# A change to a kernel

A Trainium2 kernel in raw Bass. Each change is traced through the code before it is run; then its result is given, and at the end why.

## The inputs

From the reference program:

~~~python
kernel_name = 'mk_seq_postln_d1_jaxref_r4_af8b33'
~~~

The reference program's inputs, by name, type and shape:

~~~text
L0_attn_x: float32 [8, 1024, 256]
L0_attn_Wq1: float32 [256, 256]
L0_attn_Wq2: float32 [256, 256]
L0_attn_Wk1: float32 [256, 256]
L0_attn_Wk2: float32 [256, 256]
L0_attn_Wv: float32 [512, 256]
L0_attn_Wc: float32 [256, 512]
L0_attn_gn_w: float32 [32]
L0_attn_gn_b: float32 [32]
L0_attn_gamma: float32 [32]
L0_attn_lq1: float32 [16, 1, 1]
L0_attn_lk1: float32 [16, 1, 1]
L0_attn_lq2: float32 [16, 1, 1]
L0_attn_lk2: float32 [16, 1, 1]
L0_ffn_wqkv: float32 [2, 256, 1536]
L0_ffn_q_scale: float32 [2, 64]
L0_ffn_k_scale: float32 [2, 64]
L0_ffn_wo: float32 [2, 512, 256]
L0_ffn_ln_g: float32 [2, 256]
L0_ffn_ln_b: float32 [2, 256]
L0_ffn_w1: float32 [2, 256, 1364]
L0_ffn_b1: float32 [2, 1364]
L0_ffn_w2: float32 [2, 682, 256]
L0_ffn_b2: float32 [2, 256]
~~~

## The kernel

This version passes the check below. Parts that the changes do not touch are left out, as marked.

~~~python
import math
from contextlib import ExitStack
# ... lines 3 to 8 stand in the diff
AX_X = mybir.AxisListType.X
P = 128
EPS = 1e-5
NEG = -3.0e38
START = 64
HEADS = 16
HS = 16
VC = 2 * HS
LAMBDA_INIT = 0.8 - 0.6 * math.exp(-0.3 * (12 - 1))
SCALE = 1.0 / math.sqrt(HS)
Q_PARTS = (0, 0, 0, 1, 1, 2)
K_PARTS = (0, 1, 2, 0, 1, 0)
KDIM = HS * len(Q_PARTS)
KALL = KDIM + 2
UNROLL = 4
LAYERS = 2
LHEADS = 8
LD = 64
WIN = 8
HID = 682
HB = 6
HLAST = HID - (HB - 1) * P
HPAIR = 64 + HLAST
NORM_SHIFT = 10
def done(n):
    return n + START
def sent(n):
    return 16 * n + START
# ... lines 37 to 45 left out
    for half in range(2):
# ... lines 47 to 61 left out
    b, h = divmod(g, HEADS)
    if h == 0 and b:
        return "qk", b, 14 + e
    if 1 <= h <= 2 and b:
        return "out", b - 1, 2 * (h - 1) + e
    if h == 3 and b:
        return "mean", b - 1, e
    if h == 4 and b:
        return "var", b - 1, e
    if 5 <= h <= 8 and b + 1 < nb:
        return "qk", b + 1, 2 * (h - 5) + e
    if 9 <= h <= 12 and b + 1 < nb:
        return "v", b + 1, 2 * (h - 9) + e
    if h >= 13 and b + 1 < nb:
        return "qk", b + 1, 8 + 2 * (h - 13) + e
    return None, 0, 0
def fbank(m, use):
    return 2 if (m + use) % 2 else 7
V_USE = (0, 5, 12, 18)
def score_cols(hp, n):
    return slice(hp % 2 * 256, hp % 2 * 256 + n)
TAIL_BANK = (7, 2, 2, 7)
TAIL_MEAN = (7, 2)
TAIL_VAR = (2, 7)
def half_of(W):
    return W // 4 - 1
def program(nc, d, nb):
# ... lines 89 to 101 stand in the diff
            return s
        counters = []
        ps = ctx.enter_context(nc.psum_tensor("ps", [P, 8, 512], F32))
        psb = ps[:, :, :].bitcast(BF16)
        ones = sb("ones", [P, VC], F32)
        mean_w = sb("mean_w", [P, P], F32)
        eps_c = sb("eps_c", [P, 1], F32)
        identf = sb("identf", [P, P], F32)
        base_ab = top[0]
        wqk = sb("wqk", [P, 2, 4, 2, P], F32)
        wv = sb("wv", [P, 2, 512], F32)
        lam_in = sb("lam_in", [P, 4, HEADS], F32)
        lam_t = sb("lam_t", [P, 2, HEADS], F32)
        part = sb("part", [P, 3, 4, 2, 1024], BF16)
        base_qk = top[0]
        qt = sb("qt", [P, UNROLL, 2, 1024], BF16)
        kt = sb("kt", [P, UNROLL, 2, 1024], BF16)
        pt = sb("pt", [P, 2, 2, 1024], F32)
        base_late = top[0]
        ident_b = sb("ident_b", [P, P], BF16)
        causal = sb("causal", [P, 512], BF16)
        wc = sb("wc", [P, 4, 256], F32)
        gnp = sb("gnp", [P, 3], F32)
        gsc = sb("gsc", [P, 2], F32)
        nlam = sb("nlam", [P, HEADS, VC], F32)
        xt = sb("xt", [P, 2, 2, 1024], F32)
        rest = sb("rest", [P, 2, 512], F32)
# ... lines 129 to 145 left out
        gl = sb("gl", [P, 4], F32)
        ga = sb("ga", [P, 4], F32)
        gb = sb("gb", [P, 4], F32)
        assert top[0] <= nc.sbuf_top, top[0]
        def probs(kb):
            return pt6 if kb == 6 else pt[:, kb % 2, :, :]
        def first(kb):
            return 6 * P if kb == 6 else 0
        top[0] = base_ab
        window = sb("window", [P, 2, 256], F32)
        wqkv0 = sb("wqkv0", [P, 2, 1536], F32)
        tabs = [sb(f"tab{l}", [P, WIN, 4, LD], F32) for l in range(LAYERS)]
        scl = sb("scl", [P, LAYERS, 4, LD], F32)
        xs = sb("xs", [P, 2, 1025], F32)
        sqw = sb("sqw", [P, 1024], F32)
        ra = sb("ra", [P, 2, LHEADS, LD], F32)
        rr = sb("rr", [P, 2, LHEADS, LD], F32)
        rn = sb("rn", [P, 2 * LHEADS], F32)
        lnn = sb("lnn", [P, 2 * LHEADS], F32)
        rn2 = sb("rn2", [P, 2 * LHEADS], F32)
        nt = sb("nt", [P, 2 * LHEADS], F32)
        qp = sb("qp", [P, 4, P], F32)
        kp = sb("kp", [P, 4, 2, P], F32)
        mxw = sb("mxw", [P, 4, 2], F32)
        sumw = sb("sumw", [P, 4, 2], F32)
        assert top[0] <= base_qk, top[0]
        top[0] = base_qk
# ... lines 173 to 179 stand in the diff
        assert top[0] <= base_late, top[0]
        top[0] = base_late
# ... lines 182 to 187 stand in the diff
        b1 = sb("b1", [P, 2 * HB - 1], F32)
        b2 = sb("b2", [P, 2], F32)
        xm = sb("xm", [P, 2, 1025], F32)
        gb_ = sb("gates", [P, HB, 512], F32)
        glast = sb("glast", [HLAST, 512], F32)
        hh = sb("hh", [P, HB, 512], F32)
        xo = sb("xo", [P, 2, 512], F32)
        xf = sb("xf", [P, 2, 512], F32)
        bothf = sb("bothf", [P, 2, 512], F32)
        sqx = sb("sqx", [P, 2, 512], F32)
        rlx = sb("rlx", [P, 512], F32)
        assert top[0] <= nc.sbuf_top, top[0]
        const_ready = sem("const_ready")
        w_ready = sem("w_ready")
        x_ready = [sem(f"x_ready{i}") for i in range(4)]
        ident_ready = sem("ident_ready")
        lam_ready = sem("lam_ready")
        proj_full = sem("proj_full")
        high_done = sem("high_done")
        rest_done = sem("rest_done")
        mid_done = sem("mid_done")
        low_done = sem("low_done")
        v_done = sem("v_done")
        op_ready = [sem(f"op_ready{u}") for u in range(UNROLL)]
        max_full = sem("max_full")
        max_free = sem("max_free")
        mc_done = sem("mc_done")
# ... lines 215 to 247 left out
        wo_ready = sem("wo_ready")
        lnp_ready = sem("lnp_ready")
        w1_ready = sem("w1_ready")
        b1_ready = sem("b1_ready")
        w2_ready = sem("w2_ready")
        b2_ready = sem("b2_ready")
        tab_ready = sem("tab_ready")
        k2_ready = sem("k2_ready")
        tab_done = sem("tab_done")
        edge_ready = sem("edge_ready")
        xs_ready = [sem(f"xs_ready{h}") for h in range(2)]
        qk_full = sem("qk_full")
        v_full = sem("v_full")
        vt_done = sem("vt_done")
        sqw_done = sem("sqw_done")
        ssq_done = sem("ssq_done")
        ssc_done = sem("ssc_done")
        lnq_done = sem("lnq_done")
        rn_done = sem("rn_done")
        nt_done = sem("nt_done")
        ra_done = sem("ra_done")
        rsum_done = sem("rsum_done")
        rot_done = sem("rot_done")
        s_full = sem("s_full")
        s_read = sem("s_read")
        e_done = sem("e_done")
        rc_done = sem("rc_done")
        p_ready = sem("p_ready")
# ... lines 276 to 282 stand in the diff
        ssum_done = sem("ssum_done")
        fm_full = sem("fm_full")
        fc_done = sem("fc_done")
        fs_done = sem("fs_done")
        fv_full = sem("fv_full")
        fl_done = sem("fl_done")
        fr_done = sem("fr_done")
        fn_done = sem("fn_done")
        hn_done = sem("hn_done")
        g_full = sem("g_full")
        gv_done = sem("gv_done")
        a_full = sem("a_full")
        ge_done = sem("ge_done")
        hh_done = sem("hh_done")
        w2_full = sem("w2_full")
        xo_done = sem("xo_done")
        storedb = [sem(f"storedb{h}") for h in range(2)]
        xf_ready = sem("xf_ready")
        xf_sum = sem("xf_sum")
        xfc_sum = sem("xfc_sum")
        lm_full = sem("lm_full")
        lc_done = sem("lc_done")
        lq_done = sem("lq_done")
        lqc_sum = sem("lqc_sum")
        lvar_full = sem("lvar_full")
        ll_done = sem("ll_done")
        lr_done = sem("lr_done")
        last_done = sem("last_done")
# ... lines 311 to 315 left out
        LAST = ITER * WIN
# ... lines 317 to 320 left out
        def _(sp):
# ... lines 322 to 327 left out
            def load_x(b):
                for half in range(2):
                    if b >= 2:
                        sp.wait_ge(z_done, done((b - 2) * 4 + 2 * half + 2))
                    cols = slice(half * 512, half * 512 + 512)
                    sp.dma_start(xt[:, b % 2, :, cols], d["x"][b, :, :, cols].rearrange("c p t -> p c t")).then_inc(x_ready[b % 2 * 2 + half], 16)
            def store_x(b):
                for half in range(2):
                    cols = slice(half * 512, half * 512 + 512)
                    sp.wait_ge(norm_done, done(b * 2 + half + 1))
                    sp.dma_start(d["sx"][b, :, :, cols].rearrange("c p t -> p c t"), z[:, :, cols]).then_inc(stored[half], 16)
# ... lines 339 to 354 left out
            def values_out(g):
# ... lines 356 to 361 left out
                rows = slice(VC * (h % 4), VC * (h % 4 + 1))
                sp.dma_start(ya[rows, h // 4, :], wy[64:96, h % 2, :]).then_inc(y_ready[h % 2], 16)
                sp.dma_start(yb[rows, :], wy[96:128, h % 2, :]).then_inc(y_ready[h % 2], 16)
            def fill(tile, name, l, signal):
                axes = " ".join("ijkm"[:len(tile.shape) - 1])
                sizes = {x: n for x, n in zip("jkm", tile.shape[2:])}
                sp.dma_start(tile[:], d[name][l].rearrange(f"p ({axes}) -> p {axes}", **sizes)).then_inc(signal, 16)
            def load(lb, half):
                if lb:
                    sp.wait_ge(v_full, done((lb - 1) * WIN + (5, 8)[half]))
                    sp.wait_ge(xm_done, done((2 * (lb - 1) + half) * 2 + 2))
                if lb >= nb:
                    sp.wait_ge(storedb[half], sent(lb - nb + 1))
                sp.dma_start(xs[:, :, 1 + half * 512:513 + half * 512],
                             d["sx"][lb, :, :, half * 512:half * 512 + 512].rearrange("c p t -> p c t")).then_inc(xs_ready[half], 16)
            def load_second_phase():
                for u in range(UNROLL):
                    sp.wait_ge(op_ready[u], sent(12 * ALL // UNROLL))
                for half in range(2):
                    sp.wait_ge(stored[half], sent(1))
# ... lines 382 to 409 left out
            for half in range(2):
                sp.wait_ge(stored[half], sent(nb))
            def load_first(m):
                n = m - FIRST
                b, half = divmod(n, 2)
                if n:
                    sp.wait_ge(storedf, sent(n))
# ... lines 417 to 436 left out
            fill(wo, "wo", 0, wo_ready)
# ... lines 438 to 443 left out
            for lb in range(ITER):
                if lb:
                    load(lb, 1)
                if lb == nb:
                    sp.wait_ge(wo_full, done(lb * 4))
                    fill(wo, "wo", 1, wo_ready)
# ... lines 450 to 464 left out
            sp.wait_ge(storedf, sent(HALVES - FIRST))
        @block.tensor
        def _(pe):
            pe.wait_ge(w_ready, sent(TENSORS_A))
# ... lines 469 to 485 left out
            def project_qk(b, k, bank, kcs):
                c, n, half = k // 8, k % 8 // 2, k % 2
                if kcs[0] == 0:
                    pe.wait_ge(x_ready[b % 2 * 2 + half], sent(b // 2 + 1))
# ... lines 490 to 494 left out
            def project_v(b, n, bank, blocks):
                j, t = n // 2, n % 2
                if blocks[0] == 0:
                    pe.wait_ge(x_ready[b % 2 * 2 + t], sent(b // 2 + 1))
# ... lines 499 to 504 left out
            def project_out(b, n, bank, fs):
                oc, half = n % 2, n // 2
                for f in fs:
                    pe.wait_ge(yn_done, done(b * 4 + f + 1))
                    mmi = in_columns(bank, 0, 512, wc[:, f, oc * P:(oc + 1) * P],
# ... lines 510 to 548 left out
            def piece(g, k, slot):
                r, c0, w, _ = PIECES[k % 12]
                u, i = g % UNROLL, k // 12
                if k == 0:
                    pe.wait_ge(op_ready[u], sent((g - u) * 3 + 12))
# ... lines 554 to 562 left out
            def scores(g, kb, i):
                u = g % UNROLL
                if kb == 0:
                    if g:
                        extra_read(g - 1, i)
                    if i == 0:
                        pe.wait_ge(mrow_ready, sent(2 * g + 2))
# ... lines 570 to 666 left out
            def tail_out(n, f):
                b, oc, half = nb - 1, n % 2, n // 2
# ... lines 669 to 675 left out
                mmi = pe.matmul(ps[:, TAIL_BANK[n], :], wc[:, f, oc * P:(oc + 1) * P],
# ... lines 677 to 692 left out
            def project(W, n, bank, kc):
                w, l = W % WIN, W // (nb * WIN)
                at = w * P + 1 - kc
                return pe.matmul(ps[:, bank, :], xs[:, kc, at:at + P], wqkv[l][:, kc, n * 512:n * 512 + 512],
                                 start=kc == 0, stop=kc == 1)
            def queries(W, kc):
                if W >= LAST:
                    return
                lb, w = divmod(W, WIN)
                if kc == 0:
                    if w % 4 == 0:
                        pe.wait_ge(xs_ready[w // 4], sent(lb + 1))
                    if W % (nb * WIN) == 0:
                        pe.wait_ge(wq_ready[lb // nb], sent(1))
# ... lines 707 to 714 left out
            def values(W, kc):
                m, c = half_of(W), W % 4
# ... lines 717 to 734 left out
                mmi = project(W, 2, fbank(m, V_USE[c]), kc)
# ... lines 736 to 754 left out
            def scores(W, hp):
# ... lines 756 to 763 left out
                n = P if W % WIN == 0 else 256
                for q in range(2):
                    rows = slice(64 * q, 64 * q + 64)
                    pe.matmul(ps[:, 4 + q, score_cols(hp, n)], qp[rows, hp, :],
                              kp[rows, hp, :, :].rearrange("p a k -> p (a k)")[:, 0:n], start=True, stop=True).then_inc(s_full, 1)
            def transpose_p(W, hp):
                pe.wait_ge(p_ready, done(W * 4 + hp + 1))
                pe.wait_ge(t_read, done(W * 6 + 2 + hp))
                for q in range(2):
                    for a in range(1 if W % WIN == 0 else 2):
                        mmi = pe.transpose(ps[:, 3, (2 * q + a) * P:(2 * q + a + 1) * P],
                                           sm[:, hp, q, a * P:(a + 1) * P], identf[:])
                mmi.then_inc(t_full, 1)
            def weigh(W, hp):
                n = 1 if W % WIN == 0 else 2
                if hp == 0:
                    pe.wait_ge(vt_done, done(W + 1))
                    pe.wait_ge(o_read, done(W))
                    n_last = half_of(W) - 1 - FIRST
                    if n_last >= 0 and W % 4 == 1:
                        pe.wait_ge(lc_done, done(n_last + 1))
                    if n_last >= 0 and W % 4 == 2:
                        pe.wait_ge(ll_done, done(n_last + 1))
                pe.wait_ge(t_read, done(W * 6 + 3 + hp))
                for a in range(n):
                    for q in range(2):
                        mmi = pe.matmul(ps[64 * q:64 * q + 64, 6, hp * P:(hp + 1) * P],
                                        vt[:, a, (2 * hp + q) * LD:(2 * hp + q + 1) * LD],
                                        ptw[:, hp, 2 * q + a, :], start=a == 0, stop=a == n - 1)
                mmi.then_inc(o_full, 1)
            def attention_out(m, oc, fs, beside):
                if m < 0:
                    for f in fs:
# ... lines 797 to 803 stand in the diff
                if oc == 1 and fs[0] == 0:
                    if beside:
# ... lines 806 to 815 stand in the diff
                if m < 0:
                    for c in range(2):
                        tail_mean(0, c)
                    return
                pe.wait_ge(xsum_done, done(m + 1))
                pe.matmul(ps[:, fbank(m, 3), :], mean_w[:], both[:, 0, :], start=True, stop=True).then_inc(fm_full, 1)
            def variance(m):
                if m < 0:
                    for c in range(2):
                        tail_variance(0, c)
                    return
                pe.wait_ge(ssum_done, done(m + 1))
                pe.matmul(ps[:, fbank(m, 4), :], mean_w[:], both[:, 1, :], start=True, stop=True).then_inc(fv_full, 1)
            def final_mean(m, W):
                n = m - FIRST
                if n < 0:
                    return
                pe.wait_ge(xfc_sum, done(n + 1))
                pe.wait_ge(o_read, done(W))
                pe.matmul(ps[:, 6, :], mean_w[:], bothf[:, 0, :], start=True, stop=True).then_inc(lm_full, 1)
            def final_variance(m, W):
                n = m - FIRST
                if n < 0:
                    return
                pe.wait_ge(lqc_sum, done(n + 1))
                pe.wait_ge(o_read, done(W))
                pe.wait_ge(lc_done, done(n + 1))
                pe.matmul(ps[:, 6, :], mean_w[:], bothf[:, 1, :], start=True, stop=True).then_inc(lvar_full, 1)
            def gate(m, j, beside, kcs=(0, 1)):
# ... lines 845 to 853 left out
                elif j == 0:
                    pe.wait_ge(w1_ready, sent(m // (2 * nb) + 1))
# ... lines 856 to 863 left out
                for kc in kcs:
                    if j < HB - 1:
                        mmi = pe.matmul(ps[:, fbank(m, 6 + j), :], w1[:, kc, j, :], cn[:, kc, :], start=kc == 0, stop=kc == 1)
                    else:
                        mmi = pe.matmul(ps[0:HPAIR, fbank(m, 6 + j), :], w1[:, kc, 2 * HB - 2, 0:HPAIR], cn[:, kc, :],
# ... lines 869 to 871 left out
            def hidden(m, j, beside, kcs=(0, 1)):
# ... lines 873 to 886 left out
                for kc in kcs:
                    mmi = pe.matmul(ps[:, fbank(m, 13 + j), :], w1[:, kc, HB - 1 + j, :], cn[:, kc, :], start=kc == 0, stop=kc == 1)
                if kcs[-1] == 1:
                    mmi.then_inc(a_full, 1)
            def ffn_out(m, oc, js, beside):
                if m < 0:
                    return
                if oc == 0 and js[0] == 0:
                    pe.wait_ge(w2_ready, sent(m // (2 * nb) + 1))
                    pe.wait_ge(hh_done, done(m * HB + 6))
                if oc == 1 and js[0] == 0 and beside:
                    pe.wait_ge(vt_done, done(4 * m + 8))
                for j in js:
                    rows = slice(0, P if j < HB - 1 else HLAST)
                    mmi = pe.matmul(ps[:, fbank(m, 19 + oc), :], w2[rows, j, oc * P:(oc + 1) * P], hh[rows, j, :],
# ... lines 902 to 904 left out
            def attend(W):
                m, c = half_of(W), W % 4
# ... lines 907 to 1046 left out
            m = half_of(LAST)
            for oc in range(2):
                attention_out(m, oc, range(4), False)
# ... lines 1050 to 1057 left out
            for oc in range(2):
                ffn_out(m, oc, range(HB), False)
# ... lines 1060 to 1062 left out
        def _(act):
            act.wait_ge(w_ready, sent(TENSORS_A))
# ... lines 1065 to 1068 left out
            def high(b, k, bank):
                c, n, half = k // 8, k % 8 // 2, k % 2
                if b and k % 8 == 0:
                    for u in range(UNROLL):
                        last = (b - 1) * HEADS + 8 * c + 4 + u
                        act.wait_ge(op_ready[u], sent((last - u) * 3 + 12))
                act.wait_ge(proj_full, done(b * QKV_SLOTS + (k if k < 8 else k + 8) + 1))
                act.activation(part[:, 0, n, c, half * 512:half * 512 + 512], ps[:, bank, :], ACT.Copy).then_inc(high_done, 1)
            def middle(b, k):
                c, n, half = k // 8, k % 8 // 2, k % 2
                act.wait_ge(rest_done, done(b * 16 + k + 1))
                act.activation(part[:, 1, n, c, half * 512:half * 512 + 512], rest[:, k % 2, :], ACT.Copy).then_inc(mid_done, 1)
            def keep_v(b, n, bank):
# ... lines 1082 to 1085 left out
                act.activation(va[:, group % VGROUPS, 4 * t:4 * t + 4, :],
                               ps[:, bank, :].rearrange("p (k e) -> p k e", e=P), ACT.Copy).then_inc(v_done, 1)
# ... lines 1088 to 1109 left out
            def copy_out(g, half):
# ... lines 1111 to 1113 left out
                act.activation(ev[:, half * 512:half * 512 + 512], ps[:, 4 + half, :], ACT.Copy).then_inc(ev_done, 1)
# ... lines 1115 to 1189 left out
                act.wait_ge(rot_done, done(W))
                act.activation(rn2[:, :], lnn[:, :], ACT.Exp, scale=-0.5).then_inc(rn_done, 1)
            def values(W):
                act.wait_ge(v_full, done(W + 1))
                act.wait_ge(o_full, done(W * 4))
                act.activation(vt[:, W % 2, :], ps[:, fbank(half_of(W), V_USE[W % 4]), :], ACT.Copy).then_inc(vt_done, 1)
            def place_q(W):
                if W >= LAST:
                    return
                act.wait_ge(t_full, done(W * 6 + 1))
                act.activation(qp[:, :, :], ps[:, 3, :].rearrange("p (a k) -> p a k", a=4), ACT.Copy).then_inc(t_read, 1)
            def place_k(W):
                if W >= LAST:
                    return
                act.wait_ge(t_full, done(W * 6 + 2))
                act.activation(kp[:, :, W % 2, :], ps[:, 3, :].rearrange("p (a k) -> p a k", a=4), ACT.Copy).then_inc(t_read, 1)
            def exps(W, hp):
                act.wait_ge(s_read, done(W * 4 + hp + 1))
                n = P if W % WIN == 0 else 256
                for q in range(2):
                    i = act.activation(sm[:, hp, q, 0:n], sm[:, hp, q, 0:n], ACT.Exp, scale=-1.0,
                                       bias=mxw[:, hp, q:q + 1], accum_out=sumw[:, hp, q:q + 1])
                i.then_inc(e_done, 1)
            def place_p(W, hp):
                act.wait_ge(t_full, done(W * 6 + 3 + hp))
                act.wait_ge(o_full, done(W * 4 + hp - 3))
                n = 1 if W % WIN == 0 else 2
# ... lines 1217 to 1222 stand in the diff
                    return
                act.wait_ge(fc_done, done(2 * m + 2))
                act.wait_ge(ssum_done, done(m))
                act.activation(sqf[:, :, :], cn[:, :, :], ACT.Square).then_inc(fs_done, 1)
            def inverse_deviation(m):
                if m < 0:
                    log_variance(nb - 1, 0, TAIL_VAR[0])
                    inverse_deviation_z(nb - 1, 0)
                    return
                act.wait_ge(fv_full, done(m + 1))
                act.wait_ge(fn_done, done(m))
                act.activation(rlf[:, :], ps[:, fbank(m, 4), :], ACT.Ln, bias=eps_c[:, 0:1]).then_inc(fl_done, 1)
                act.wait_ge(fl_done, done(m + 1))
                act.activation(rlf[:, :], rlf[:, :], ACT.Exp, scale=-0.5).then_inc(fr_done, 1)
            def scale_bias(m):
                if m < 0:
                    return
                act.wait_ge(lnp_ready, sent(m // (2 * nb) + 1))
                act.wait_ge(fn_done, done(m + 1))
                for kc in range(2):
                    act.activation(cn[:, kc, :], cn[:, kc, :], ACT.Identity,
                                   scale=lnp[:, 0, kc:kc + 1], bias=lnp[:, 1, kc:kc + 1]).then_inc(hn_done, 1)
            def final_squares(m):
                n = m - FIRST
                if n < 0:
                    return
                act.wait_ge(lc_done, done(n + 1))
# ... lines 1250 to 1258 left out
                act.wait_ge(ll_done, done(n + 1))
                act.activation(rlx[:, :], rlx[:, :], ACT.Exp, scale=-0.5).then_inc(lr_done, 1)
            def gate_out(m, j):
                if m < 0:
                    return
                if j == 0:
                    act.wait_ge(b1_ready, sent(m // (2 * nb) + 1))
                    act.wait_ge(hh_done, done(m * HB))
                act.wait_ge(g_full, done(m * HB + j + 1))
                if j < HB - 1:
                    act.activation(gb_[:, j, :], ps[:, fbank(m, 6 + j), :], ACT.Identity,
                                   bias=b1[:, j:j + 1]).then_inc(gv_done, 1)
                else:
                    act.activation(gb_[0:HPAIR, j, :], ps[0:HPAIR, fbank(m, 6 + j), :], ACT.Identity,
                                   bias=b1[0:HPAIR, 2 * HB - 2:2 * HB - 1]).then_inc(gv_done, 1)
            def gelu_table(m):
                if m >= 0:
                    act.preload_act_table_set("gelu_and_others")
            def gelu(m, j):
                if m < 0:
                    return
                act.wait_ge(gv_done, done(m * HB + j + 1))
                if j < HB - 1:
                    act.activation(gb_[:, j, :], gb_[:, j, :], ACT.Gelu).then_inc(ge_done, 1)
                else:
                    act.activation(glast[:, :], gb_[64:HPAIR, j, :], ACT.Gelu).then_inc(ge_done, 1)
            def exp_table(m):
                if m >= 0:
                    act.preload_act_table_set("natural_log_exp_and_others")
            def attend(W):
                m, c = half_of(W), W % 4
                if c == 0:
                    exps(W, 0)
                    exps(W, 1)
                    place_p(W, 0)
                    exps(W, 2)
                    exps(W, 3)
                    squares(W + 1)
                    values(W)
                    place_p(W, 1)
                    inverse_norms(W + 1)
                    place_p(W, 2)
# ... lines 1301 to 1306 stand in the diff
                    exps(W, 1)
                    inverse_deviation(m)
                    place_p(W, 0)
                    squares(W + 1)
                    scale_bias(m)
                    inverse_norms(W + 1)
                    values(W)
                    place_p(W, 1)
                    exps(W, 2)
                    gate_out(m, 0)
                    gate_out(m, 1)
                    exps(W, 3)
                    place_p(W, 2)
                    gate_out(m, 2)
                    place_p(W, 3)
# ... lines 1322 to 1327 stand in the diff
                    if m < 0:
                        squares_z(nb - 1, 1)
                elif c == 2:
                    exps(W, 0)
                    exps(W, 1)
                    squares(W + 1)
                    final_inverse(m - 1)
                    place_p(W, 0)
                    values(W)
                    inverse_norms(W + 1)
                    gelu_table(m)
                    gelu(m, 0)
                    gelu(m, 1)
                    gelu(m, 2)
                    gelu(m, 3)
                    gelu(m, 4)
                    gelu(m, 5)
                    exp_table(m)
                    exps(W, 2)
                    exps(W, 3)
                    place_p(W, 1)
                    place_p(W, 2)
# ... lines 1350 to 1355 stand in the diff
                else:
                    exps(W, 0)
                    exps(W, 1)
                    exps(W, 2)
                    place_p(W, 0)
                    squares(W + 1)
                    inverse_norms(W + 1)
                    values(W)
                    place_p(W, 1)
                    exps(W, 3)
                    place_p(W, 2)
# ... lines 1367 to 1372 stand in the diff
            place_q(0)
            place_k(0)
            for W in range(LAST):
                attend(W)
            m = half_of(LAST)
            final_squares(m - 1)
            squared_deviations(m)
            final_inverse(m - 1)
            inverse_deviation(m)
            scale_bias(m)
            for j in range(HB):
                gate_out(m, j)
            gelu_table(m)
            for j in range(HB):
                gelu(m, j)
            exp_table(m)
            final_squares(m)
            final_inverse(m)
        @block.vector
        def _(dve):
            dve.memset(mc[:, :, :, :], NEG).then_inc(const_ready, 1)
            dve.memset(kt[96:128, :, :, :], -1.0).then_inc(const_ready, 1)
            dve.wait_ge(w_ready, sent(TENSORS_A))
            dve.tensor_copy(ident_b[:], identf[:]).then_inc(ident_ready, 1)
            dve.tensor_tensor(lam_t[:, :, :], lam_in[:, 0:2, :], lam_in[:, 2:4, :], ALU.mult).then_inc(lam_ready, 1)
            dve.wait_ge(lam_ready, done(2))
            dve.tensor_scalar(lam_t[:, :, :], lam_t[:, :, :], 1.0, None, ALU.add).then_inc(lam_ready, 1)
# ... lines 1400 to 1402 left out
            dve.tensor_tensor(lam_t[:, 0, :], lam_t[:, 1, :], lam_t[:, 0, :], ALU.subtract).then_inc(lam_ready, 1)
# ... lines 1404 to 1411 left out
            def residual(b, k, bank):
# ... lines 1413 to 1418 left out
                dve.tensor_tensor(rest[:, k % 2, :], ps[:, bank, :], part[:, 0, n, c, half * 512:half * 512 + 512],
                                  ALU.subtract).then_inc(rest_done, 1)
            def add_x(b, n, bank):
                oc, cols = n % 2, slice(n // 2 * 512, n // 2 * 512 + 512)
                dve.wait_ge(out_full, done(b * 4 + n + 1))
                if b:
                    dve.wait_ge(stored[n // 2], sent(b))
                dve.tensor_tensor(z[:, oc, cols], ps[:, bank, :], xt[:, b % 2, oc, cols], ALU.add).then_inc(z_done, 1)
            def centre_z(b, half, bank):
                zh = z[:, :, half * 512:half * 512 + 512]
                dve.wait_ge(mean_full, done(b * 2 + half + 1))
                dve.tensor_tensor(zh, zh, ps[:, bank, :].unsqueeze(1).broadcast_to([P, 2, 512]),
                                  ALU.subtract).then_inc(cen_done, 1)
# ... lines 1432 to 1451 left out
            def two_parts(g, slot):
# ... lines 1453 to 1457 left out
                dve.tensor_tensor(nm[:, 1, :, :], mm[:, :, :], nm[:, 0, :, :], ALU.subtract).then_inc(nm_done, 1)
            def copy_maxima(g, slot):
                dve.wait_ge(max_full, done(slot + 1))
                if g:
                    dve.wait_ge(mrow_ready, sent(2 * g))
                dve.tensor_copy(mt[:, :], psb[0:32, bank_of(slot), 0:P]).then_inc(max_free, 1)
            def normalise_head(g):
                dve.wait_ge(rb_done, done(g + 1))
                if g >= 2:
                    dve.wait_ge(y_ready[g % 2], sent(g - g % 2))
                dve.tensor_tensor(wy[64:128, g % 2, :], ev[0:64, :], rb, ALU.mult).then_inc(wy_done, 1)
            def sum_group(J):
                for p in range(2):
                    dve.wait_ge(y_ready[p], sent(4 * J + 4))
# ... lines 1472 to 1478 left out
            def over_time(J):
                j = J % 4
                of = slice(j, j + 1)
# ... lines 1482 to 1545 left out
            dve.wait_ge(tab_ready, sent(2))
            for l in range(LAYERS):
                dve.tensor_tensor(tabs[l][:, :, :, :].rearrange("p w a e -> p w (a e)"),
                                  tabs[1][:, :, :, :].rearrange("p w a e -> p w (a e)"),
                                  scl[:, l, :, :].rearrange("p a e -> p (a e)").unsqueeze(1).broadcast_to([P, WIN, 4 * LD]),
# ... lines 1551 to 1562 left out
            def rotate_own(W):
                if W >= LAST:
                    return
                w, l = W % WIN, W // (nb * WIN)
# ... lines 1567 to 1572 left out
            def rotate_other(W):
                if W >= LAST:
                    return
                w, l = W % WIN, W // (nb * WIN)
# ... lines 1577 to 1580 left out
                    dve.tensor_tensor(rr[:, :, :, lo:lo + 32], src[:, :, :, frm:frm + 32],
                                      t[:, :, 1:2, lo:lo + 32].broadcast_to([P, 2, LHEADS, 32]),
                                      ALU.mult).then_inc(ra_done, 1)
            def combine(W):
                if W >= LAST:
                    return
                flat = lambda t: t[:, :, :, :].rearrange("p a h e -> p (a h e)")
                dve.wait_ge(ra_done, done(W * 3 + 3))
                dve.tensor_tensor(flat(rr), flat(ra), flat(rr), ALU.add).then_inc(rsum_done, 1)
                dve.wait_ge(rsum_done, done(W + 1))
                dve.wait_ge(nt_done, done(W * 4 + 4))
                r3 = rr[:, :, :, :].rearrange("p a h e -> p (a h) e")
                dve.tensor_tensor(r3, r3, nt[:, :].unsqueeze(2).broadcast_to([P, 2 * LHEADS, LD]),
                                  ALU.mult).then_inc(rot_done, 1)
            def largest(W, hp):
                dve.wait_ge(s_full, done((W * 4 + (hp | 1)) * 2 + 2))
                dve.wait_ge(t_full, done(W * 6 - 3 + hp))
                n = P if W % WIN == 0 else 256
                for q in range(2):
                    i = dve.tensor_tensor_reduce(out=sm[:, hp, q, 0:n], in0=ps[:, 4 + q, score_cols(hp, n)],
                                                 in1=window[:, W % 2, 0:n], scale=-1.0, scalar=-NEG,
                                                 op0=ALU.add, op1=ALU.min, accum_out=mxw[:, hp, q:q + 1])
                i.then_inc(s_read, 1)
            def normalise(W, hp):
                dve.wait_ge(e_done, done(W * 4 + hp + 1))
                dve.reciprocal(sumw[:, hp, :], sumw[:, hp, :]).then_inc(rc_done, 1)
                dve.wait_ge(rc_done, done(W * 4 + hp + 1))
                n = P if W % WIN == 0 else 256
# ... lines 1609 to 1617 stand in the diff
                    return
                if m == 0 and oc == 0:
                    dve.wait_ge(edge_ready, done(1))
                at = slice(1 + m % 2 * 512, 513 + m % 2 * 512)
                dve.wait_ge(wo_full, done(2 * m + oc + 1))
                dve.tensor_tensor(xm[:, oc, at], ps[:, fbank(m, 1 + oc), :], xs[:, oc, at], ALU.add).then_inc(xm_done, 1)
            def centre(m):
                if m < 0:
                    centre_z(nb - 1, 0, TAIL_MEAN[0])
                    return
                at = 1 + m % 2 * 512
                dve.wait_ge(xm_done, done(2 * m + 2))
                dve.wait_ge(fm_full, done(m + 1))
                for kc in range(2):
                    dve.tensor_tensor(cn[:, kc, :], xm[:, kc, at - kc:at - kc + 512], ps[:, fbank(m, 3), :],
                                      ALU.subtract).then_inc(fc_done, 1)
            def divide(m):
                if m < 0:
                    divide_z(nb - 1, 0)
                    return
                dve.wait_ge(fr_done, done(m + 1))
                dve.tensor_tensor(cn[:, :, :], cn[:, :, :], rlf[:, :].unsqueeze(1).broadcast_to([P, 2, 512]),
                                  ALU.mult).then_inc(fn_done, 1)
            def final_add(m):
                n = m - FIRST
                if n < 0:
                    return
                dve.wait_ge(xo_done, done(2 * m + 2))
                dve.wait_ge(xf_ready, sent(n + 1))
                dve.tensor_tensor(xf[:, :, :], xo[:, :, :], xf[:, :, :], ALU.add).then_inc(xf_sum, 1)
            def final_centre(m):
# ... lines 1649 to 1652 left out
                dve.tensor_tensor(xf[:, :, :], xf[:, :, :], ps[:, 6, :].unsqueeze(1).broadcast_to([P, 2, 512]),
                                  ALU.subtract).then_inc(lc_done, 1)
# ... lines 1655 to 1661 left out
            def gated(m, j):
# ... lines 1663 to 1667 left out
                if j < HB - 1:
                    dve.wait_ge(a_full, done(m * (HB - 1) + j + 1))
                    dve.scalar_tensor_tensor(hh[:, j, :], ps[:, fbank(m, 13 + j), :], b1[:, HB - 1 + j:HB + j], gb_[:, j, :],
# ... lines 1671 to 1673 left out
            def output(m, oc):
# ... lines 1675 to 1677 left out
                if oc == 0:
                    dve.wait_ge(b2_ready, sent(m // (2 * nb) + 1))
                    if m <= FIRST:
                        dve.wait_ge(storedb[1 - half], sent((m + 1) // 2))
                    else:
                        dve.wait_ge(xf_sum, done(m - FIRST))
                dve.wait_ge(w2_full, done(2 * m + oc + 1))
                dve.scalar_tensor_tensor(xo[:, oc, :], ps[:, fbank(m, 19 + oc), :], b2[:, oc:oc + 1],
                                         xm[:, oc, 1 + half * 512:513 + half * 512], ALU.add, ALU.add).then_inc(xo_done, 1)
            def attend(W):
                m, c = half_of(W), W % 4
# ... lines 1689 to 1778 left out
            m = half_of(LAST)
# ... lines 1780 to 1794 left out
        def _(pool):
# ... lines 1796 to 1806 left out
            def low_parts(b, k):
                c, n, half = k // 8, k % 8 // 2, k % 2
                pool.wait_ge(mid_done, done(b * 16 + k + 1))
                pool.tensor_tensor(part[:, 2, n, c, half * 512:half * 512 + 512], rest[:, k % 2, :],
                                   part[:, 1, n, c, half * 512:half * 512 + 512], ALU.subtract).then_inc(low_done, 1)
# ... lines 1812 to 1829 left out
            def window_step(kb):
                if kb == 1:
                    for u in range(UNROLL):
                        pool.wait_ge(op_ready[u], sent(12 * ALL // UNROLL))
# ... lines 1834 to 1864 left out
                pool.tensor_tensor(nt[:, :], rn2[:, :], rn2[:, :], ALU.mult).then_inc(nt_done, 1)
                pool.wait_ge(nt_done, done(W * 4 + 1))
                pool.tensor_tensor(nt[:, :], nt[:, :], rn[:, :], ALU.mult).then_inc(nt_done, 1)
                pool.wait_ge(nt_done, done(W * 4 + 2))
                pool.tensor_scalar(nt[:, :], nt[:, :], -0.5, 1.5, ALU.mult, ALU.add).then_inc(nt_done, 1)
                pool.wait_ge(nt_done, done(W * 4 + 3))
                pool.tensor_tensor(nt[:, :], nt[:, :], rn2[:, :], ALU.mult).then_inc(nt_done, 1)
            def sum_channels(m):
                at = 1 + m % 2 * 512
                pool.wait_ge(xm_done, done(2 * m + 2))
                pool.wait_ge(fm_full, done(m))
                pool.tensor_tensor(both[:, 0, :], xm[:, 0, at:at + 512], xm[:, 1, at - 1:at + 511], ALU.add).then_inc(xsum_done, 1)
            def sum_squares(m):
                pool.wait_ge(fs_done, done(m + 1))
                pool.wait_ge(fv_full, done(m))
                pool.tensor_tensor(both[:, 1, :], sqf[:, 0, :], sqf[:, 1, :], ALU.add).then_inc(ssum_done, 1)
            def final_channels(m):
                n = m - FIRST
                if n < 0:
                    return
                pool.wait_ge(xf_sum, done(n + 1))
                pool.wait_ge(lm_full, done(n))
                pool.tensor_tensor(bothf[:, 0, :], xf[:, 0, :], xf[:, 1, :], ALU.add).then_inc(xfc_sum, 1)
            def final_sum_squares(m):
                n = m - FIRST
                if n < 0:
                    return
# ... lines 1892 to 1897 stand in the diff
                if W + 1 < LAST:
                    combine(W + 1)
                if W == 3:
# ... lines 1901 to 1906 stand in the diff
                    sum_squares(m)
                if m >= 0 and W % 4 == 1:
                    final_sum_squares(m - 1)
            m = half_of(LAST)
            final_channels(m - 1)
            sum_channels(m)
            final_sum_squares(m - 1)
            sum_squares(m)
            final_channels(m)
            final_sum_squares(m)
def rotary_tables(np):
    f = np.float32
    n = WIN * P
    half = np.arange(0, LD, 2, dtype=f)
    inv = f(1.0) / f(10000.0) ** (half / f(LD))
    t = np.arange(n, dtype=f)
    ang = t[:, None] * inv[None, :]
    base = (half + f(0.4 * LD)) / f(1.4 * LD)
    decay = base[None, :].astype(f) ** ((t - n // 2) / f(64.0))[:, None]
    cos, sin = np.cos(ang), np.sin(ang)
    up = f(2.0 ** NORM_SHIFT)
    rows = [np.concatenate([cos, cos], 1) * np.concatenate([decay, decay], 1) * f(8.0) * up,
            np.concatenate([-sin, sin], 1) * np.concatenate([decay, decay], 1) * f(8.0) * up,
            np.concatenate([cos, cos], 1) / np.concatenate([decay, decay], 1) * up,
            np.concatenate([-sin, sin], 1) / np.concatenate([decay, decay], 1) * up]
    tab = np.stack(rows, 1).astype(f)
    return tab.reshape(WIN, P, 4, LD).transpose(1, 0, 2, 3)
def layouts(inp):
# ... lines 1935 to 1937 left out
    nb = f["attn_x"].shape[0]
# ... lines 1939 to 1947 left out
    flat = lambda a: a.reshape(LAYERS, a.shape[1], -1)
    out["wqkv"] = flat(f["ffn_wqkv"].reshape(LAYERS, 2, P, 1536).transpose(0, 2, 1, 3))
    out["wo"] = flat(f["ffn_wo"].reshape(LAYERS, 4, P, 256).transpose(0, 2, 1, 3))
# ... lines 1951 to 1975 left out
_INS = ["x", "wqk", "wv", "wc", "gnp", "lam", "identf", "wqkv", "wo", "w1", "w2", "b1", "b2", "lnp", "scl", "tabc"]
def kernel(**inputs):
# ... lines 1978 to 1983 left out
    nb = laid["x"].shape[0]
    arrays, d = {}, {}
    for name in _INS:
        a = laid[name]
        arrays[f"in_{name}"] = a
        d[name] = nc.dram_tensor(f"in_{name}", a.shape, _mybir.dt.from_np(a.dtype), kind="ExternalInput").ap()
# ... lines 1990 to 1994 left out
~~~

## The check

Each version is built for the chip and then run in the instruction-level simulator with its race detector on. The run must end, and the outputs must be finite and agree with the reference within bounds. A version can fail by a data race, a semaphore race, a deadlock, NaN or inf, wrong values, a read of memory that it has not written, or a refusal by the build. The simulator fills memory that was never written with NaN and refuses most reads of bytes that still belong to an earlier tile.

## Change 1, to the kernel above

~~~diff
--- before.py
+++ after.py
@@ -3,6 +3,7 @@
 import concourse.bass as bass
 from concourse import mybir
 F32 = mybir.dt.float32
+F32R = mybir.dt.float32r
 BF16 = mybir.dt.bfloat16
 ALU = mybir.AluOpType
 ACT = mybir.ActivationFunctionType
@@ -89,13 +90,17 @@
     assert nb % 2 == 0
     with ExitStack() as ctx:
         top = [nc.sbuf_base]
+        places = {}
         def sb(name, shape, dt):
             n = 2 if dt == BF16 else 4
             for x in shape[1:]:
                 n *= x
             at = (top[0] + 31) // 32 * 32
             top[0] = at + n
+            places[name] = at
             return nc.alloc_sbuf_tensor_at(name, shape, dt, offset=at)
+        def low_of(tile, name, shape):
+            return nc.alloc_sbuf_tensor_at(name, shape, F32R, offset=places[tile])
         def sem(name):
             s = ctx.enter_context(nc.semaphore(name))
             counters.append(s)
@@ -173,7 +178,8 @@
         sm = sb("sm", [P, 4, 2, 256], F32)
         vt = sb("vt", [P, 2, 512], F32)
         ptw = sb("ptw", [P, 4, 4, P], F32)
-        ot = sb("ot", [P, 4, 1024], F32)
+        oth = sb("oth", [P, 4, 512], F32R)
+        otl = sb("otl", [P, 4, 512], F32R)
         cn = sb("cn", [P, 2, 512], F32)
         sqf = sb("sqf", [P, 2, 512], F32)
         both = sb("both", [P, 2, 512], F32)
@@ -182,6 +188,8 @@
         wqkv = [wqkv0, sb("wqkv1", [P, 2, 1536], F32)]
         rlf = sb("rlf", [P, 512], F32)
         wo = sb("wo", [P, 4, 256], F32)
+        wol = low_of("wo", "wol", [P, 4, 256])
+        woh = sb("woh", [P, 4, 256], F32R)
         w1 = sb("w1", [P, 2, 2 * HB - 1, P], F32)
         w2 = sb("w2", [P, HB, 256], F32)
         lnp = sb("lnp", [P, 2, 2], F32)
@@ -276,7 +284,10 @@
         t_full = sem("t_full")
         t_read = sem("t_read")
         o_full = sem("o_full")
+        oh_done = sem("oh_done")
         o_read = sem("o_read")
+        woh_done = sem("woh_done")
+        wol_done = sem("wol_done")
         wo_full = sem("wo_full")
         xm_done = sem("xm_done")
         xsum_done = sem("xsum_done")
@@ -797,7 +808,7 @@
                         tail_out(oc, f)
                     return
                 if oc == 0 and fs[0] == 0:
-                    pe.wait_ge(wo_ready, sent(m // (2 * nb) + 1))
+                    pe.wait_ge(wol_done, done(m // (2 * nb) + 1))
                     pe.wait_ge(o_read, done(4 * m + 4))
                     if m:
                         pe.wait_ge(xo_done, done(2 * m))
@@ -806,10 +817,11 @@
                         pe.wait_ge(vt_done, done(4 * m + 5))
                     else:
                         pe.wait_ge(xo_done, done(2 * m - 1))
-                half = m % 2
+                cols = slice(oc * P, (oc + 1) * P)
                 for f in fs:
-                    mmi = pe.matmul(ps[:, fbank(m, 1 + oc), :], wo[:, f, oc * P:(oc + 1) * P],
-                                    ot[:, f, half * 512:half * 512 + 512], start=f == 0, stop=f == 3)
+                    for n, (w, v) in enumerate(((woh, oth), (woh, otl), (wol, oth))):
+                        mmi = pe.matmul(ps[:, fbank(m, 1 + oc), :], w[:, f, cols], v[:, f, :],
+                                        start=f == 0 and n == 0, stop=f == 3 and n == 2)
                 if fs[-1] == 3:
                     mmi.then_inc(wo_full, 1)
             def mean(m):
@@ -1217,6 +1229,16 @@
                 act.activation(ptw[:, hp, :, :].rearrange("p (q a) k -> p q a k", q=2)[:, :, 0:n, :],
                                ps[:, 3, :].rearrange("p (q a k) -> p q a k", q=2, a=2)[:, :, 0:n, :],
                                ACT.Copy).then_inc(t_read, 1)
+            def split_wo(l):
+                act.wait_ge(wo_ready, sent(l + 1))
+                act.activation(woh[:, :, :], wo[:, :, :], ACT.Copy).then_inc(woh_done, 1)
+            def heads_high(W):
+                m, c = half_of(W), W % 4
+                act.wait_ge(o_full, done(W * 4 + 4))
+                if c == 0 and m >= 0:
+                    act.wait_ge(wo_full, done(2 * m + 2))
+                act.activation(oth[:, :, c * P:(c + 1) * P], ps[:, 6, :].rearrange("p (a q) -> p a q", a=4),
+                               ACT.Copy).then_inc(oh_done, 1)
             def squared_deviations(m):
                 if m < 0:
                     squares_z(nb - 1, 0)
@@ -1301,6 +1323,7 @@
                     place_p(W, 3)
                     place_q(W + 1)
                     place_k(W + 1)
+                    heads_high(W)
                     squared_deviations(m)
                 elif c == 1:
                     exps(W, 0)
@@ -1322,6 +1345,7 @@
                     gate_out(m, 3)
                     place_q(W + 1)
                     place_k(W + 1)
+                    heads_high(W)
                     gate_out(m, 4)
                     gate_out(m, 5)
                     final_squares(m - 1)
@@ -1350,6 +1374,7 @@
                     place_p(W, 3)
                     place_q(W + 1)
                     place_k(W + 1)
+                    heads_high(W)
                     if m < 0:
                         log_variance(nb - 1, 1, TAIL_VAR[1])
                         inverse_deviation_z(nb - 1, 1)
@@ -1367,6 +1392,9 @@
                     place_p(W, 3)
                     place_q(W + 1)
                     place_k(W + 1)
+                    heads_high(W)
+                    if W % (nb * WIN) == 3:
+                        split_wo(W // (nb * WIN))
             squares(0)
             inverse_norms(0)
             over_time(nb * 4 - 1)
@@ -1609,9 +1637,10 @@
                 dve.tensor_tensor(sm[:, hp, :, 0:n], sm[:, hp, :, 0:n],
                                   sumw[:, hp, :].unsqueeze(2).broadcast_to([P, 2, n]), ALU.mult).then_inc(p_ready, 1)
             def heads_out(W):
-                w = W % WIN
-                dve.wait_ge(o_full, done(W * 4 + 4))
-                dve.tensor_copy(ot[:, :, w * P:(w + 1) * P], ps[:, 6, :].rearrange("p (a q) -> p a q", a=4)).then_inc(o_read, 1)
+                cols = slice(W % 4 * P, W % 4 * P + P)
+                dve.wait_ge(oh_done, done(W + 1))
+                dve.tensor_tensor(otl[:, :, cols], ps[:, 6, :].rearrange("p (a q) -> p a q", a=4), oth[:, :, cols],
+                                  ALU.subtract).then_inc(o_read, 1)
             def residual(m, oc):
                 if m < 0:
                     add_x(nb - 1, oc, TAIL_BANK[oc])
@@ -1892,6 +1921,9 @@
                 pool.wait_ge(lq_done, done(n + 1))
                 pool.wait_ge(lvar_full, done(n))
                 pool.tensor_tensor(bothf[:, 1, :], sqx[:, 0, :], sqx[:, 1, :], ALU.add).then_inc(lqc_sum, 1)
+            def split_wo(l):
+                pool.wait_ge(woh_done, done(l + 1))
+                pool.tensor_tensor(wol[:, :, :], wo[:, :, :], woh[:, :, :], ALU.subtract).then_inc(wol_done, 1)
             combine(0)
             for W in range(LAST):
                 m = half_of(W)
@@ -1901,6 +1933,8 @@
                     for half in range(2):
                         pool.wait_ge(stored[half], sent(nb))
                     pool.memset(xm[:, :, 0:1], 0.0).then_inc(edge_ready, 1)
+                if W % (nb * WIN) == 3:
+                    split_wo(W // (nb * WIN))
                 if m >= 0 and W % 4 == 0:
                     final_channels(m - 1)
                     sum_channels(m)
~~~

### Trace

1. Hunks in order.
- F32R is defined; `sb` records offsets in `places`; `low_of` makes an F32R tensor at a recorded offset.
- `ot` [P,4,1024] becomes `oth` and `otl`, each [P,4,512] F32R.
- `wol` shares `wo`'s bytes; `woh` is new, 4096 bytes.
- Semaphores `oh_done`, `woh_done`, `wol_done` are added.
- PE `attention_out` waits on `wol_done` instead of `wo_ready` and issues three matmuls per f.
- ACT gains `split_wo` and `heads_high`, the latter called in all four branches of `attend`.
- DVE `heads_out` waits on `oh_done` and subtracts.
- Pool gains `split_wo` at `W % (nb * WIN) == 3`.

2. Space. In the base_qk overlay: sm 8192 + vt 4096 + ptw 8192 + oth 8192 + otl 8192 + cn, sqf, both 12288 = 49152, against qt + kt + pt = 49152. That is exact, as before. The late area needs about 93344 bytes with `woh`, on a base_late near 112160, so about 205500. The Trainium skill (SBUF) puts usable space near 208 KiB, 212992 bytes. About 7 KiB remains before `sbuf_base`, so this closes.

3. Operand rules. `oth` is an ACT copy from PSUM to SBUF. `otl` is a DVE operation with one PSUM input and one SBUF input. `wol` is a Pool operation on SBUF only. Both matmul operands are F32R and each is written under an F32R name. Output is 512 fp32 columns, one bank. Nothing illegal shows. The Trainium skill does not say how F32R rounds.

4. Accumulation. `start` holds only for f=0, n=0, and `stop` for f=3, n=2. The terms are high·high, high·low and low·high; only low·low is dropped. If `fs` is split over calls, the flags still fall on the first and last matmul, and `wo_full` still rises once per oc. Values should stay close to fp32.

5. Is the in-place `wol = wo - woh` ordered? ACT reads `wo` after `wo_ready` and increments `woh_done`; Pool waits `woh_done`, done(l+1), then writes the same elements it reads. PE waits `wol_done`, done(m//(2nb)+1): for m=0 done(1), for m=2nb done(2). PE therefore also has `woh`. The refill at lb=nb waits `wo_full`, done(4nb), which is all 2nb halves of layer 0 times two. The second DMA follows every read of `wol`, and ACT's second write of `woh` follows that DMA. No race.

6. Is `woh` free at first write? It lies at late offsets 18432 to 22528, inside phase A's `xt` (about 7.5 to 23.9 KB). The last `xt` read is `add_x(nb-1)`, which precedes the z stores. SP waits `stored[half]`, sent(nb), before `fill(wo, "wo", 0, ...)`, and ACT waits on that fill. The tensors shifted up by 4096 either follow that same wait or are first used for m >= 0. The fills between are left out but stand after the wait.

7. Does ACT's wait for `wo_ready` at the end of W=3 hang? SP needs the tail stored. The printed ACT parts of that tail are at c=0, 1 and 2, and `scale_bias` returns for m<0. Pool at W=3 already waits for the same stores before its own split, and `combine(4)` is earlier in its queue. ACT's `place_k(4)` is thus satisfied, and Pool's wait for `woh_done` is met. At W=8nb+3, `place_q(8nb+4)` already required xs half 1 of lb=nb, so SP has passed `load(nb, 1)`; the fill is the next printed item, waiting only on done(4nb), given by `attention_out(2nb-1)` in W=8nb. No cycle.

8. The narrower heads buffer. At W=4, c=0, m=0, ACT waits `wo_full` done(2) before overwriting columns 0 to 127; the last readers are `attention_out(0, 0..1)`. At W=8, m=1, done(4). At the last c=0, W=LAST-4, m=half_of(W), done(2m+2) again covers exactly the previous half. For c=1..3 ACT queue order and that earlier wait cover it. `otl` is written only after `oh_done`, done(W+1), so it inherits the same order. For W<4, m=-1 skips the wait and nothing has read the buffer.

9. Does the c=0 wait deadlock? `attention_out(m, 1)` beside needs `vt_done` done(4m+5), which is `values(4m+4)`, earlier in ACT's same branch. Its oc=0 start needs `o_read` done(4m+4), of the previous W, and `xo_done` done(2m), of the previous half. It does not need `residual`. Could PE place it after `weigh(W+1, 0)`? ACT's `squared_deviations(m)`, right after `heads_high`, needs `fc_done`, hence `mean` and both attention outputs, before ACT reaches `exps(W+1, 0)`. So PE already had them before `weigh(W+1, 0)`. The place of `final_mean` is in left-out lines; nothing printed puts it first.

10. Bank 6. PE's `weigh` → `o_full` → ACT read → `oh_done` → DVE read → `o_read` → the next PE write. The two reads are serial, which matters since the Trainium skill (PSUM) says two readers on one bank also collide. `weigh` hp=0, `final_mean` and `final_variance` wait `o_read`, still one increment per W. `lc_done` and `ll_done` protect the later reads.

11. New coupling elsewhere: `heads_high` follows `place_p(W, 3)` in every branch, so the fourth `weigh` is feedable. In c=1, `gate_out(m, 4)` and 5 come after it; a gate that reuses a bank needs the result two earlier, and gate 5 needs gate 3's, which precedes `heads_high`. PE's exact interleave is left out. DVE's wait now includes ACT's `place_k(W+1)`, which rests on rotations for W+1; DVE's order is left out and no printed line opposes it.

12. First reads: PE reads `oth` and `otl` after `o_read` done(4m+4), so all 512 columns are written. In phase A these bytes belonged to kt and pt, whose matmul reads precede `o_full` in PE order.

13. Forecast: the riskiest access is the overwrite of `oth` now that it holds one half instead of two; `act.wait_ge(wo_full, done(2 * m + 2))` closes it. What remains is a possible queue-order cycle in unprinted lines. A pass is expected.

Verdict before the run: it passes the check (chance of passing: 79 in 100).

### Result

The version passed the check. It also gave the right result on a Trainium2 chip.

## Why change 1 passed

A near version deadlocked:

~~~text
DeadlockException: Deadlock detected!
simulate(): machine quiescent with 20 timeline(s) still parked — deadlock:
  Core 0: DVE waits for ACT, ACT waits for SP, SP waits for DVE.
  Core 0: DVE is stuck at I-8282
~~~

From that version to this one:

~~~diff
--- before.py
+++ after.py
@@ -1310,6 +1310,4 @@
             def attend(W):
                 m, c = half_of(W), W % 4
-                if W % (nb * WIN) == 2:
-                    split_wo(W // (nb * WIN))
                 if c == 0:
                     exps(W, 0)
@@ -1396,4 +1394,6 @@
                     place_k(W + 1)
                     heads_high(W)
+                    if W % (nb * WIN) == 3:
+                        split_wo(W // (nb * WIN))
             squares(0)
             inverse_norms(0)
@@ -1928,6 +1928,4 @@
             for W in range(LAST):
                 m = half_of(W)
-                if W % (nb * WIN) == 2:
-                    split_wo(W // (nb * WIN))
                 if W + 1 < LAST:
                     combine(W + 1)
@@ -1936,4 +1934,6 @@
                         pool.wait_ge(stored[half], sent(nb))
                     pool.memset(xm[:, :, 0:1], 0.0).then_inc(edge_ready, 1)
+                if W % (nb * WIN) == 3:
+                    split_wo(W // (nb * WIN))
                 if m >= 0 and W % 4 == 0:
                     final_channels(m - 1)
~~~

The weakest place is ACT's blocking wait for the weights, `act.wait_ge(wo_ready, sent(l + 1))`. SP reaches `fill(wo, "wo", 0, wo_ready)` only after `sp.wait_ge(stored[half], sent(nb))` for both halves, and each store waits for `norm_done`.

The near version called `split_wo` at the top of ACT's W=2. The last half's `log_variance(nb - 1, 1, TAIL_VAR[1])` and `inverse_deviation_z(nb - 1, 1)` come later in that same W=2 branch. So ACT waited for SP's fill, SP for the final store, and DVE, which normalises that half, for ACT, whose `exps(2, 0)` and inverse deviation both come after that wait. The message names this ring: "DVE waits for ACT, ACT waits for SP, SP waits for DVE". Which instruction I-8282 is goes unsaid.

The passing version calls it at the end of W=3, under `if W % (nb * WIN) == 3:`, after that tail work. Pool's call also moved, behind `combine(4)` and a wait for the same stores. At its old place it would block before `combine(3)` while ACT still needs W=3's rotated queries and keys (that mix: not run).

The first reader, `attention_out(0, ...)`, belongs to W=4, so the later split is still in time. The deciding rule comes from the code: a wait must not precede, on its own queue, work that its signal needs.

The trace in hindsight. The forecast was right. Step 7 decided it: it places the tail's ACT parts "at c=0, 1 and 2", ahead of the split at the end of W=3, and puts `combine(4)` before Pool's wait. The space sums recount to 49152 and 93344 bytes, and 4nb is the right count for the refill. Steps 9 and 11 rested in part on left-out PE and DVE order, and step 3 left F32R rounding open. The pass settles those queue orders for the simulator, and the correct chip result supports them and the arithmetic there. Step 13 named the `oth` overwrite as riskiest and left "a possible queue-order cycle" as the remaining doubt; the near version's failure was such a cycle; its ACT and SP lines are printed, while its DVE link is named by the message.

To carry over. When a change adds a blocking wait for a load to a compute queue, trace what the loading queue waits for first, and check that none of that work stands later on the same compute queue.
